# A change to a kernel

A Trainium2 kernel in raw Bass. Each change is traced through the code before it is run; then its result is given, and at the end why.

## The inputs

From the reference program:

~~~python
kernel_name = 'mk_gnn_ffn_d1_gnn_r8_1d9767'
~~~

The reference program's inputs, by name, type and shape:

~~~text
x: float32 [1250, 768]
src: int32 [40000]
dst: int32 [40000]
L0_gnn_W1: float32 [768, 768]
L0_gnn_a_src1: float32 [8, 96]
L0_gnn_a_dst1: float32 [8, 96]
L0_gnn_b1: float32 [768]
L0_gnn_W2: float32 [768, 768]
L0_gnn_a_src2: float32 [1, 768]
L0_gnn_a_dst2: float32 [1, 768]
L0_gnn_b2: float32 [768]
L0_ffn_phi: float32 [64, 16, 768]
L0_ffn_ln_g: float32 [64, 768]
L0_ffn_ln_b: float32 [64, 768]
L0_ffn_w1: float32 [64, 768, 1536]
L0_ffn_b1: float32 [64, 1536]
L0_ffn_w2: float32 [64, 1536, 768]
L0_ffn_b2: float32 [64, 768]
~~~

## The kernel

This version passes the check below. Parts that the changes do not touch are left out, as marked.

~~~python
from contextlib import ExitStack
import concourse.bass as bass
from concourse import mybir
from concourse.alu_op_type import AluOpType as ALU
F32 = mybir.dt.float32
BF16 = mybir.dt.bfloat16
F16 = mybir.dt.float16
U16 = mybir.dt.uint16
I32 = mybir.dt.int32
ACT = mybir.ActivationFunctionType
AX_X = mybir.AxisListType.X
RMAX = bass.bass_isa.ReduceOp.max
NODES = 1250
NP = 125
NT = NODES // NP
D = 768
KD = D // 128
HALF = D // 2
HEADS = 8
HC = D // HEADS
EDGES = 40000
NGROUP = 40
ECH = EDGES // NGROUP // NP
WIN = 50
NWIN = NODES // WIN
SLOPE = 0.2
NO_EDGE = -1e30
MAX_FLOOR = -1e20
EPS_LN = 1e-5
EPS_PHI = 1e-6
EPS_Z = 1e-16
NEXP = 64
PSLOT = 16
SLOTS = NEXP * PSLOT
ST = SLOTS // 128
GE = NEXP // ST
HID = 2 * D
KH = HID // 128
RING = 12
RW = HID
class Chain:
    def __init__(self, eng, sem):
        self.eng, self.sem, self.n, self.base, self.turn = eng, sem, 0, 0, 0
    def step(self, ins):
        ins.then_inc(self.sem, 1)
        self.n += 1
        self.eng.wait_ge(self.sem, self.turn + self.base + self.n)
    def enter(self, i, per):
        self.start, self.per, self.turn = self.n, per, i * per
    def leave(self, count):
        assert self.n - self.start == self.per, (self.n - self.start, self.per)
        self.n, self.turn = self.start, 0
        if isinstance(count, int):
            self.n += count * self.per
        else:
            self.base = count * self.per
def gnn_ffn(nc, x, src, dst, W1, a_src1, a_dst1, b1, W2, a_src2, a_dst2, b2,
            phi, ln_g, ln_b, w1, fb1, w2, fb2, out):
    with ExitStack() as ctx:
        WORDS = 53200
        arena = ctx.enter_context(nc.sbuf_tensor("arena", [128, WORDS], F32))
        ps = ctx.enter_context(nc.psum_tensor("ps", [128, 8, 512], F32))
        def sem(name):
            return ctx.enter_context(nc.semaphore(name))
        def at(off, *shape, parts=128, dtype=F32):
            n = 1
            for s in shape:
                n *= s
            size = 2 if dtype in (BF16, F16, U16) else 4
            words = (n * size + 3) // 4
            assert off + words <= WORDS, (off, words)
            v = arena[0:parts, off:off + words]
            if dtype != F32:
                v = v.bitcast(dtype)
            v = v[:, 0:n]
            if len(shape) == 2:
                v = v.rearrange("p (a b) -> p a b", b=shape[1])
            elif len(shape) == 3:
                v = v.rearrange("p (a b c) -> p a b c", b=shape[1], c=shape[2])
            elif len(shape) == 4:
                v = v.rearrange("p (a b c d) -> p a b c d", b=shape[1], c=shape[2], d=shape[3])
            return v
        H1 = at(0, NT, HEADS, HC + 1, parts=NP)
        CNT_OFF = 7760
        CNT3 = at(CNT_OFF, NT, NODES + WIN, parts=NP, dtype=U16)
        ALS_OFF = CNT_OFF + 6500
        ALS = at(ALS_OFF, HEADS, NODES, parts=NP)
        ALS2 = at(ALS_OFF + 6200, NODES, parts=NP)
        E_OFF = ALS_OFF + 10000
        X = at(E_OFF, NT, D, parts=NP)
        H2 = at(E_OFF, NT, D + 1, parts=NP)
        F_OFF = E_OFF + 7690
        NEGC = at(F_OFF, NODES, parts=NP, dtype=BF16)
        NEGS = at(F_OFF + 625, NT, NODES, parts=NP, dtype=BF16)
        neg_dram = nc.dram_tensor("neg_dram", (NT, NP, NODES), BF16, kind="Internal").ap()
        G_OFF = F_OFF + 6875
        W1A = at(G_OFF, KD, 2, HALF + 8)
        W2A = at(G_OFF, KD, 2, HALF + 1)
        WK = G_OFF + 4704
        TR = [at(WK + 1250 * r, NODES, parts=NP) for r in range(4)]
        TS = [at(F_OFF + 1875 + 1250 * r, NODES, parts=NP) for r in range(2)]
        PR = [at(WK + 5000, NT, NP, parts=NP), at(F_OFF + 4375, NT, NP, parts=NP)]
# ... lines 103 to 105 left out
        SM = WK + 8536
        IDENT = at(SM, 128)
        ALD = at(SM + 128, NT, HEADS, parts=NP)
        ALD2 = at(SM + 208, NT, parts=NP)
        M0 = at(SM + 218, HEADS, parts=NP)
        TN = at(SM + 226, HEADS, parts=NP)
        NM = at(SM + 234, HEADS, parts=NP)
        NL = at(SM + 320, HEADS, parts=NP)
        ALU8 = at(SM + 328, NT, HEADS, parts=NP)
        ALU8B = at(SM + 408, NT, parts=NP)
        RZ = at(SM + 242, HEADS, parts=NP)
        ALSN = [at(SM + 250 + 8 * s, HEADS, parts=NP) for s in range(2)]
        MV = at(SM + 266, NT, 2, parts=NP)
# ... lines 119 to 121 left out
        STD = at(SM + 286, NT, parts=NP)
        RSTD = at(SM + 296, NT, parts=NP)
        XH = [at(WK + 768 * s, D, parts=NP) for s in range(2)]
        XT = [at(WK + 1536 + 750 * s, KD, NP) for s in range(2)]
        AVEC = [at(WK + 3036 + 768 * s, 2, HALF) for s in range(2)]
        BST = at(WK + 4600, NT, 2, 6, parts=NP)
        SRCI = at(F_OFF, NGROUP, ECH, parts=NP, dtype=I32)
        DSTI = at(F_OFF + 320, NGROUP, ECH, parts=NP, dtype=I32)
        SRCF = at(F_OFF + 640, NGROUP * ECH, parts=NP)
        DSTF = at(F_OFF + 960, NGROUP, ECH, parts=NP)
        TA = at(F_OFF + 1280, NGROUP * ECH, parts=NP)
        KEYB = at(F_OFF + 1600, NGROUP * ECH, parts=NP)
        KEYA = at(F_OFF + 1920, NGROUP, ECH, parts=NP)
        KEY = at(F_OFF + 2240, NGROUP, ECH, parts=NP)
        TD = at(F_OFF + 2560, NGROUP, ECH, parts=NP)
        MK = at(F_OFF + 2880, NGROUP, ECH, parts=NP)
        GST = at(F_OFF + 3200, 2, NGROUP, parts=NP)
        GAR = at(F_OFF + 3280, 2, NGROUP, parts=NP)
        SPAN = at(F_OFF + 3360, NGROUP, parts=NP)
        FLG = at(F_OFF + 3400, 2, parts=NP)
        D0 = at(F_OFF + 3404, NGROUP, parts=NP)
        D0I = at(F_OFF + 3444, NGROUP, parts=NP, dtype=I32)
        WPI = at(F_OFF + 3484, 1, parts=NP, dtype=I32)
        IOI = at(F_OFF + 3500, NT * WIN, parts=NP, dtype=I32)
        IOB = at(F_OFF + 4000, 128, parts=NP, dtype=F16)
        IOK = at(F_OFF + 4064, NT * WIN, parts=NP, dtype=F16)
        OHR = 4
        OB = [at(F_OFF + 4320 + 64 * r, 128, parts=NP, dtype=F16) for r in range(OHR)]
        OK = [at(F_OFF + 4576 + 250 * r, NT * WIN, parts=NP, dtype=F16) for r in range(OHR)]
        CF = [at(WK + 1250 * r, NT, NP, parts=NP) for r in range(2)]
        AW = [at(768 * r, 2, HALF) for r in range(2)]
        AW2 = [at(WK + 6250, 2, HALF), at(WK + 5000, 2, HALF)]
        EL = at(WK + 5000, D, parts=NP)
        PHR = at(ALS_OFF, ST, D)
        B2R = at(WK + 7768, D, parts=NP)
        X2 = at(0, NT, D, parts=NP)
        CT_OFF = 7760
        CT = at(CT_OFF, ST, NODES)
        XH2_OFF = CT_OFF + 10000
        XH2 = at(XH2_OFF, NT, D + 1, parts=NP)
        L_OFF = XH2_OFF + 7690
        L = at(L_OFF, NT, SLOTS, parts=NP)
        PHT_OFF = L_OFF + 10240
        PHT = at(PHT_OFF, KD, SLOTS)
        XGT = at(PHT_OFF, KD, SLOTS)
        CM_OFF = PHT_OFF + 6144
        CMB = at(CM_OFF, SLOTS, parts=NP)
        PRE_OFF = CM_OFF + 1024
        GT = at(PRE_OFF, KD, NEXP)
        BT = at(PRE_OFF + 384, KD, NEXP)
        FB2T = at(PRE_OFF + 768, KD, NEXP)
        FB1T = at(PRE_OFF + 1152, KH, NEXP)
        FW = PRE_OFF + 1920
        XC = [at(FW + 768 * s, D, parts=NP) for s in range(2)]
        XCT = [at(FW + 1536 + 750 * s, KD, NP) for s in range(2)]
        XSW = at(FW, D)
        LC = [at(FW + 3040, SLOTS, parts=NP), at(FW + 5988, SLOTS, parts=NP)]
        CC = [at(FW + 4064, SLOTS, parts=NP), at(CM_OFF, SLOTS, parts=NP)]
        DIAG = at(FW + 3040, ST, 128)
        DC = [at(FW + 1536, NT, 128, parts=NP), at(FW + 2816, NT, 128, parts=NP)]
        SM2 = FW + 5088
        assert SM2 + 900 + SLOTS <= SM, (SM2, SM)
        CMX = at(SM2, ST, NT)
        CMN = at(SM2 + 80, ST)
        ONES = at(SM2 + 230, 128)
        NRM = at(SM2 + 360, KD, PSLOT)
        NRR = at(SM2 + 456, KD, PSLOT)
        RM = [at(SM2 + 580 + s, 1, parts=NP) for s in range(2)]
        RS = [at(SM2 + 582 + s, 1, parts=NP) for s in range(2)]
        RI = [at(SM2 + 584 + s, 1, parts=NP) for s in range(2)]
        CSI = at(SM2 + 555, 1)
        SST = at(SM2 + 556, 2, 6)
        SMV = at(SM2 + 568, 2)
        SSD = at(SM2 + 570, 1)
        SRD = at(SM2 + 571, 1)
        SQ = [at(FW, SLOTS), at(FW + 1024, SLOTS)]
        LDP = [at(FW + 2048, D, parts=NEXP), at(FW + 2816, D, parts=NEXP), at(FW + 3584, D, parts=NEXP)]
        LDB = at(L_OFF, HID, parts=NEXP)
        ring_off = [XH2_OFF + RW * s for s in range(11)] + [FW + 2816]
        RG = [at(o, RW) for o in ring_off]
        EW = FW
        CTC = at(EW, NODES)
        YT = at(EW + 1250, KD, 128)
        YS = at(EW + 2018, D)
        HB = at(EW + 4360, KH, PSLOT)
        HT = at(EW + 4552, KH, PSLOT)
        assert EW + 4744 <= SM
        L1_STEPS = 2 * HEADS + 7
        def PST(k, n, bank):
            v = ps[:, bank:min(bank + 3, 8), :].rearrange("p a (b n) -> p (a b) n", n=128)
            return v[:, k:k + n, 0:NP]
        def PSW(bank, n, width=128):
            return ps[:, bank:bank + 2, :].rearrange("p a (b n) -> p (a b) n", n=128)[:, 0:n, 0:width]
        x_in = sem("x_in"); w1_in = sem("w1_in"); avec_in = sem("avec_in"); edges_in = sem("edges_in")
# ... lines 216 to 246 left out
        w_in = [sem(f"w_in{s}") for s in range(RING)]
        w_used = sem("w_used"); hb_ready = sem("hb_ready"); h_ready = sem("h_ready")
        yT_ready = sem("yT_ready"); y_psum = sem("y_psum"); y_ready = sem("y_ready"); ctc_ready = sem("ctc_ready")
        part_psum = sem("part_psum"); part_added = sem("part_added"); out_done = sem("out_done")
# ... lines 251 to 253 left out
        def _(sp):
            for v, a in ((SRCI, src), (DSTI, dst)):
                sp.dma_start(v, a.rearrange("(g p j) -> p g j", p=NP, j=ECH)).then_inc(edges_in, 16)
            for v, a in zip(AVEC, (a_src1, a_dst1)):
                sp.dma_start(v.rearrange("p f c -> p (f c)"), a.rearrange("h c -> (h c)")[None, :].to_broadcast([128, D])).then_inc(avec_in, 16)
            for k in range(KD):
                sp.dma_start(W1A[:, k, :, 0:HALF], W1[128 * k:128 * k + 128, :].rearrange("p (f c) -> p f c", f=2)).then_inc(w1_in, 16)
            for i in range(NT):
                sp.dma_start(X[:, i, :], x[NP * i:NP * i + NP, :]).then_inc(x_in, 16)
            sp.dma_start(B1R, b1[None, :].to_broadcast([NP, D])).then_inc(b1row_in, 16)
            sp.wait_ge(h1_psum, NT)
            for k in range(KD):
                sp.dma_start(W2A[:, k, :, 0:HALF], W2[128 * k:128 * k + 128, :].rearrange("p (f c) -> p f c", f=2)).then_inc(w2_in, 16)
            for v, a in zip(AVEC, (a_src2, a_dst2)):
                sp.dma_start(v.rearrange("p f c -> p (f c)"), a[0:1, :].to_broadcast([128, D])).then_inc(avec2_in, 16)
            with sp.Fori(0, NT // 2) as t:
                for s in range(2):
                    sp.wait_ge(neg_ready, t * 2 + (s + 1) + 1)
                    sp.dma_start(neg_dram[bass.ds(t * 2 + s, 1)].rearrange("o p n -> p (o n)"), NEGS[:, bass.ds(t * 2 + s, 1), :].rearrange("p o n -> p (o n)")).then_inc(neg_saved, 16)
            sp.wait_ge(neg_saved, 16 * NT)
            with sp.Fori(0, NT) as i:
                sp.wait_ge(masked, i * HEADS + 1)
                sp.dma_start(NEGC, neg_dram[bass.ds(i, 1)].rearrange("o p n -> p (o n)")).then_inc(neg_in, 16)
            sp.wait_ge(masked, NT * HEADS + 1)
            sp.dma_start(NEGC, neg_dram[0]).then_inc(neg2_in, 16)
            sp.wait_ge(o_psum, NT * HEADS + 2)
            for i in range(NT):
                sp.dma_start(X2[:, i, :], x[NP * i:NP * i + NP, :]).then_inc(x_again, 16)
            sp.dma_start(PHR, phi.rearrange("n p d -> (n p) d").rearrange("(t q) d -> q t d", q=128)).then_inc(phi_in, 16)
            sp.wait_ge(o1_ready, NT + 1)
            sp.dma_start(B2R, b2[None, :].to_broadcast([NP, D])).then_inc(b2row_in, 16)
            with sp.Fori(1, NT) as i:
                sp.wait_ge(masked2, i)
                sp.dma_start(NEGC, neg_dram[bass.ds(i, 1)].rearrange("o p n -> p (o n)")).then_inc(neg2_in, 16)
            sp.wait_ge(x2_ready, NT + 2)
            for v, a in zip(LDP, (ln_g, ln_b, fb2)):
                sp.dma_start(v, a).then_inc(par_in, 16)
            sp.dma_start(LDB, fb1).then_inc(par_in, 16)
            with sp.Fori(0, NEXP) as e:
                for s in range(RING):
                    sp.wait_ge(w_used, e * RING + (s + 1))
                    if s < KD:
                        rows = w1[bass.ds(e, 1), 128 * s:128 * s + 128, :].rearrange("o p h -> (o p) h")
                        sp.dma_start(RG[s], rows).then_inc(w_in[s], 16)
                    else:
                        k = 2 * (s - KD)
                        rows = w2[bass.ds(e, 1), 128 * k:128 * k + 256, :].rearrange("o (j p) d -> p (o j) d", p=128)
                        sp.dma_start(RG[s].rearrange("p (j d) -> p j d", j=2), rows).then_inc(w_in[s], 16)
            for i in range(NT):
                sp.wait_ge(part_added, NT * (ST - 1) + i + 3)
                sp.dma_start(out[NP * i:NP * i + NP, :], X2[:, i, :]).then_inc(out_done, 16)
            sp.wait_ge(out_done, 16 * NT)
        @block.gpsimd
        def _(pool):
            g = nc.gpsimd
            c = Chain(pool, pool_c)
            c.step(g.memset(IDENT, 0.0))
            g.affine_select(out=IDENT, in_=IDENT, compare_op=ALU.not_equal, fill=1.0, base=0,
                            pattern=[[-1, 128]], channel_multiplier=1).then_inc(ident_ready, 1)
            g.iota(IOI, pattern=[[1, NT * WIN]], base=1, channel_multiplier=0).then_inc(iota_ready, 1)
            g.memset(at(CNT_OFF, NT * (NODES + WIN) // 2, parts=NP), 0.0).then_inc(cnt_zero, 1)
            pool.wait_ge(span_ready, 2)
            g.partition_all_reduce(GAR.rearrange("p a b -> p (a b)"), GST.rearrange("p a b -> p (a b)"), NP, RMAX).then_inc(span_all, 1)
            pool.wait_ge(wa_ready, 2 * KD)
            g.memset(H1[:, :, :, HC:HC + 1], 1.0).then_inc(h1_ones, 1)
            pool.sem_inc(summed, 2)
            with pool.Fori(0, NT) as i:
                for h in range(HEADS):
                    pool.wait_ge(upper_ready, i * HEADS + (h + 1))
                    g.tensor_tensor(TR[h % 4], TR[h % 4], TS[h % 2], ALU.add).then_inc(summed, 1)
            pool.wait_ge(h2_stored, NT + 1)
            g.memset(H2[:, :, D:D + 1], 1.0).then_inc(h2_ones, 1)
            pool.wait_ge(x_again, 16 * NT)
            pool.wait_ge(b2row_in, 16)
            for i in range(NT):
                g.tensor_tensor(X2[:, i, :], X2[:, i, :], B2R, ALU.add).then_inc(xb_ready, 1)
                if i == 0:
                    pool.sem_inc(summed2, 2)
            with pool.Fori(0, NT // 2) as t:
                for s in range(2):
                    pool.wait_ge(upper2_ready, t * 2 + (s + 1))
                    g.tensor_tensor(TR[s], TR[s], TS[s], ALU.add).then_inc(summed2, 1)
            pool.wait_ge(phT_psum, ST)
            pool.wait_ge(x2_ready, NT + 2)
            g.memset(ONES, 1.0).then_inc(ones_ready, 1)
            g.memset(XH2[:, :, D:D + 1], 1.0).then_inc(ones_ready, 1)
            pool.sem_inc(xh2_stored, 2)
            pool.sem_inc(l_stored, 2)
            with pool.Fori(0, NT // 2) as t:
                for s in range(2):
                    pool.wait_ge(xc_ready, t * 2 + (s + 1))
                    g.tensor_copy(XH2[:, bass.ds(t * 2 + s, 1), 0:D].rearrange("p o d -> p (o d)"), XC[s]).then_inc(xh2_stored, 1)
                for s in range(2):
                    pool.wait_ge(lc_ready, t * 2 + (s + 3))
                    g.tensor_copy(L[:, bass.ds(t * 2 + s, 1), :].rearrange("p o d -> p (o d)"), LC[s]).then_inc(l_stored, 1)
            pool.wait_ge(xg_ready, ST + 1)
            pool.wait_ge(cT_stored, NT + 1)
            with pool.Fori(0, ST) as gr:
                pool.wait_ge(part_psum, gr * NT + 1)
                g.tensor_copy(CTC, CT[:, bass.ds(gr, 1), :].rearrange("p o n -> p (o n)")).then_inc(ctc_ready, 1)
        @block.scalar
        def _(act):
# ... lines 356 to 361 left out
            with act.Fori(0, NT // 2) as t:
                for s in range(2):
                    act.wait_ge(xT_psum, t * 2 + (s + 1) + 1)
                    a.copy(XT[s][:, 0:3, :], ps[:, 2 * s, 0:375].rearrange("p (a b) -> p a b", b=NP))
                    a.copy(XT[s][:, 3:6, :], ps[:, 2 * s + 1, 0:375].rearrange("p (a b) -> p a b", b=NP)).then_inc(xT_ready, 1)
                for s in range(2):
                    act.wait_ge(h1_psum, t * 2 + (s + 1))
# ... lines 369 to 385 left out
            with act.Fori(0, NT) as i:
                def upper(h):
                    act.wait_ge(masked, i * HEADS + (h + 1) + 1)
                    act.wait_ge(summed, i * HEADS + (h + 1))
                    a.activation(TS[h % 2], TR[h % 4], ACT.Relu, scale=(1 - SLOPE) / SLOPE,
                                 bias=ALU8[:, bass.ds(i, 1), h:h + 1].rearrange("p a b -> p (a b)")).then_inc(upper_ready, 1)
# ... lines 392 to 407 left out
                a.copy(ALD2[:, bass.ds(i, 1)], ps[0:NP, 4, HALF:HALF + 1])
                a.copy(ALS2N[:, bass.ds(i, 1)], ps[0:NP, 3, HALF:HALF + 1]).then_inc(h2_stored, 1)
            act.wait_ge(als2_psum, 1)
            a.copy(ALS2.rearrange("p (a n) -> p a n", n=NP), PST(0, NT, 0)[0:NP]).then_inc(als2_stored, 1)
            act.wait_ge(ald2_scaled, 1)
            with act.Fori(0, NT // 2) as t:
# ... lines 414 to 424 left out
            for s in range(ST):
                act.wait_ge(phT_psum, s + 1)
                a.copy(PHT[:, :, 128 * s:128 * s + 128], PSW(2 * (s % 2), KD)).then_inc(phT_stored, 1)
            act.wait_ge(par_psum, 1)
            for q, w in enumerate((GT, BT, FB2T)):
                a.copy(w, ps[:, 4 + q, 0:KD * NEXP].rearrange("p (k n) -> p k n", n=NEXP))
            act.wait_ge(par_psum, 2)
            a.copy(FB1T[:, 0:8, :], ps[:, 0, :].rearrange("p (k n) -> p k n", n=NEXP))
            a.copy(FB1T[:, 8:12, :], ps[:, 1, 0:4 * NEXP].rearrange("p (k n) -> p k n", n=NEXP)).then_inc(par_stored, 1)
            act.wait_ge(nrm_ready, 1)
            a.activation(NRM, NRM, ACT.Sqrt).then_inc(nrs_ready, 1)
# ... lines 436 to 438 left out
            with act.Fori(0, NT // 2) as t:
# ... lines 440 to 444 left out
                for s in range(2):
                    act.wait_ge(l_psum, t * 2 + (s + 1))
                    act.wait_ge(l_stored, t * 2 + (s + 1))
                    act.wait_ge(lT_psum, t * 2 + (s + 1))
                    a.copy(LC[s].rearrange("p (a n) -> p a n", n=512), ps[0:NP, 2 + 2 * s:4 + 2 * s, :]).then_inc(lc_ready, 1)
                    act.wait_ge(rm_ready, t * 2 + (s + 1))
                    act.wait_ge(cT_psum, t * 2 + (s + 1))
                    a.activation(CC[s], LC[s], ACT.Exp, bias=RM[s], accum_out=RS[s]).then_inc(ce_ready, 1)
                for s in range(2):
                    act.wait_ge(cT_psum, t * 2 + (s + 3))
                    a.copy(CT[:, :, bass.ds((t * 2 + s) * NP, NP)], PSW(6, ST, NP)).then_inc(cT_stored, 1)
            act.wait_ge(cmb_psum, 1)
            a.copy(CMB.rearrange("p (a n) -> p a n", n=512), ps[0:NP, 4:6, :]).then_inc(cmb_stored, 1)
            def disp(s, p):
                act.wait_ge(ds_ready, s + 1)
                a.activation(DC[p], DC[p], ACT.Exp).then_inc(dexp_ready, 1)
            def spread(s):
                act.wait_ge(xsv_ready, s + 1)
                a.activation(SSD, SSD, ACT.Sqrt).then_inc(xstd_ready, 1)
            def body(t, more):
                disp(2 * t + 1, 1)
                spread(2 * t)
                if more:
                    disp(2 * t + 2, 0)
                spread(2 * t + 1)
# ... lines 470 to 473 left out
            with act.Fori(0, ST) as gr:
                with act.Fori(0, GE) as q:
                    act.wait_ge(hb_ready, gr * GE + q + 1)
                    a.activation(HT, HB, ACT.Gelu).then_inc(h_ready, 1)
                act.wait_ge(y_psum, gr + 2)
                a.copy(YS.rearrange("p (f d) -> p f d", f=2), ps[:, 2:4, 0:HALF]).then_inc(y_ready, 1)
        @block.vector
        def _(dve):
# ... lines 482 to 576 left out
            def shift(al, j, done):
                c.step(v.tensor_scalar(TN[:, j:j + 1], M0[:, j:j + 1], 1 / SLOPE, al, ALU.mult, ALU.add))
                c.step(v.scalar_tensor_tensor(out=NM[:, j:j + 1], in0=TN[:, j:j + 1], scalar=SLOPE, in1=TN[:, j:j + 1],
                                              op0=ALU.mult, op1=ALU.max))
                v.scalar_tensor_tensor(out=NL[:, j:j + 1], in0=al, scalar=SLOPE, in1=NM[:, j:j + 1],
                                       op0=ALU.mult, op1=ALU.subtract).then_inc(done, 1)
# ... lines 583 to 585 left out
                def mask(h):
                    if h == 0:
                        dve.wait_ge(neg_in, i * 16 + 16)
                    dve.wait_ge(eT_psum, i * HEADS + (h + 1))
                    dve.sem_inc(slot_taken, 1)
                    v.tensor_tensor_reduce(out=TR[h % 4], in0=NEGC, in1=ALS[:, h, :], scale=SLOPE, scalar=MAX_FLOOR,
                                           op0=ALU.add, op1=ALU.max, accum_out=M0[:, h:h + 1]).then_inc(masked, 1)
                    dve.wait_ge(masked, i * HEADS + (h + 1) + 1)
                    shift(ALD[:, bass.ds(i, 1), h:h + 1].rearrange("p a b -> p (a b)"), h, shift_ready)
# ... lines 595 to 622 left out
            def mask2(i, s):
                dve.wait_ge(neg2_in, i * 16 + 16)
                dve.wait_ge(als2_stored, 1)
                dve.sem_inc(slot_taken, 1)
                v.tensor_tensor_reduce(out=TR[s], in0=NEGC, in1=ALS2, scale=SLOPE, scalar=MAX_FLOOR,
                                       op0=ALU.add, op1=ALU.max, accum_out=M0[:, s:s + 1]).then_inc(masked2, 1)
                dve.wait_ge(masked2, i + 1)
                shift(ALD2[:, bass.ds(i, 1)], s, shift2_ready)
            def weights2(i, s):
                dve.wait_ge(eT2_psum, i + 1)
                v.tensor_tensor(PR[s], PST(0, NT, 0)[0:NP], CNT3[:, :, bass.ds(i * NP, NP)], ALU.mult).then_inc(p2_ready, 1)
# ... lines 634 to 646 left out
            def body2(t, i, more):
                c.enter(t, 2 * 6 + (2 * 2 if more else 0))
                for s in range(2):
                    weights2(i + s, s)
                for s in range(2):
                    if more:
                        mask2(i + (2 + s), s)
                for s in range(2):
                    finish2(i + s, s)
# ... lines 656 to 709 left out
            def less(s, p):
                dve.wait_ge(xs_psum, s + 1)
                v.tensor_tensor(DC[p], L[:, :, bass.ds(s * 128, 128)],
                                CMB[:, bass.ds(s * 128, 128)].unsqueeze(1).to_broadcast([NP, NT, 128]), ALU.add).then_inc(ds_ready, 1)
# ... lines 714 to 728 left out
            def gain(s, p):
                dve.wait_ge(xsT_psum, s + 2)
                xg = XGT[:, :, bass.ds(s * 128, 128)].rearrange("p k (n q) -> p k n q", q=PSLOT)
                c.step(v.tensor_tensor(xg, PSW(4 + 2 * p, KD).rearrange("p k (n q) -> p k n q", q=PSLOT),
                                       GT[:, :, bass.ds(s * GE, GE)].unsqueeze(3).to_broadcast([128, KD, GE, PSLOT]), ALU.mult))
                v.tensor_tensor(xg, xg, BT[:, :, bass.ds(s * GE, GE)].unsqueeze(3).to_broadcast([128, KD, GE, PSLOT]),
                                ALU.add).then_inc(xg_ready, 1)
            def body3(t, a, more):
                c.enter(t, 2 * 7)
                less(a + 1, 1)
                inputs(a, 0)
                gain(a, 0)
                if more:
                    less(a + 2, 0)
                inputs(a + 1, 1)
                gain(a + 1, 1)
# ... lines 745 to 752 left out
            with dve.Fori(0, ST) as gr:
                with dve.Fori(0, GE) as q:
                    e = gr * GE + q
                    dve.wait_ge(w_used, e * RING + (RING + KD))
                    v.tensor_tensor(HB, ps[:, 0, 0:KH * PSLOT].rearrange("p (k n) -> p k n", n=PSLOT),
                                    FB1T[:, :, bass.ds(e, 1)].to_broadcast([128, KH, PSLOT]), ALU.add).then_inc(hb_ready, 1)
                    dve.wait_ge(w_used, e * RING + 2 * RING)
                    dve.wait_ge(y_psum, gr + 1)
                    v.tensor_tensor(YT[:, :, bass.ds(q * PSLOT, PSLOT)], ps[:, 1, 0:KD * PSLOT].rearrange("p (k n) -> p k n", n=PSLOT),
                                    FB2T[:, :, bass.ds(e, 1)].to_broadcast([128, KD, PSLOT]), ALU.add).then_inc(yT_ready, 1)
                for m in range(NT):
                    dve.wait_ge(part_psum, gr * NT + (m + 2))
                    xm = X2[:, m, :].rearrange("p (f d) -> p f d", f=2)
                    v.tensor_tensor(xm, ps[0:NP, 4 + 2 * (m % 2):6 + 2 * (m % 2), 0:HALF], xm, ALU.add).then_inc(part_added, 1)
        @block.tensor
        def _(pe):
# ... lines 769 to 816 left out
                def turn(h):
                    pe.wait_ge(e_ready, i * HEADS + (h + 1))
                    if h >= 2:
                        pe.wait_ge(p_ready, i * HEADS + (h - 1))
                    else:
                        pe.wait_ge(h2_stored, i + 1)
                    for k in range(NT):
                        last = m.transpose(PST(k, 1, 3 * (h % 2))[0:NP, 0, :], TR[h % 4][:, NP * k:NP * k + NP], IDENT[0:NP, 0:NP])
                    last.then_inc(eT_psum, 1)
# ... lines 826 to 851 left out
            def turn2(i, s):
                pe.wait_ge(e2_ready, i + 1)
                pe.wait_ge(p2_ready, i + 1)
                for k in range(NT):
                    last = m.transpose(PST(k, 1, 0)[0:NP, 0, :], TR[s][:, NP * k:NP * k + NP], IDENT[0:NP, 0:NP])
                last.then_inc(eT2_psum, 1)
            def gather2(i, s):
                pe.wait_ge(p2_ready, i + 2)
                pe.wait_ge(x2_ready, i + 1)
                for f in range(2):
                    for k in range(NT):
                        last = m.matmul(ps[0:NP, 3 + 2 * s + f, 0:HALF + f], PR[s][:, k, :], H2[:, k, f * HALF:f * HALF + HALF + f],
                                        start=(k == 0), stop=(k == NT - 1))
                last.then_inc(o2_psum, 1)
            def body(i, more):
                turn2(i + 1, 1)
                gather2(i, 0)
                if more:
                    turn2(i + 2, 0)
                gather2(i + 1, 1)
# ... lines 872 to 885 left out
            pe.wait_ge(par_in, 64)
            for q in range(3):
# ... lines 888 to 891 left out
            for k in range(KH):
                last = m.transpose(ps[:, k // 8, NEXP * (k % 8):NEXP * (k % 8) + NEXP], LDB[:, 128 * k:128 * k + 128], IDENT[0:NEXP, 0:NEXP])
# ... lines 894 to 934 left out
            def sums(s, p):
                pe.wait_ge(dexp_ready, s + 1)
                pe.wait_ge(xs_ready, s + 1)
                for f in range(2):
                    for k in range(NT):
                        last = m.matmul(ps[:, 2 * p + f, 0:HALF + f], DC[p][:, k, :], XH2[:, k, f * HALF:f * HALF + HALF + f],
                                        start=(k == 0), stop=(k == NT - 1))
                last.then_inc(xs_psum, 1)
            def flip(s, p):
                pe.wait_ge(xs_ready, s + 3)
                pe.wait_ge(xg_ready, s + 1)
                for k in range(KD):
                    last = m.transpose(PSW(4 + 2 * p, KD)[:, k, :], XSW[:, 128 * k:128 * k + 128], IDENT)
                last.then_inc(xsT_psum, 1)
            def body(s, more):
                sums(s + 1, 1)
                flip(s, 0)
                if more:
                    sums(s + 2, 0)
                flip(s + 1, 1)
# ... lines 955 to 961 left out
            pe.sem_inc(w_used, RING)
            pe.sem_inc(y_psum, 1)
            pe.sem_inc(yT_ready, 1)
            pe.sem_inc(part_psum, 1)
            pe.sem_inc(part_added, 2)
            with pe.Fori(0, ST) as gr:
                with pe.Fori(0, GE) as q:
                    e = gr * GE + q
                    for s in range(KD):
                        pe.wait_ge(w_in[s], e * 16 + 16)
                        for j in range(KH):
                            last = m.matmul(ps[:, 0, PSLOT * j:PSLOT * j + PSLOT], RG[s][:, 128 * j:128 * j + 128], XGT[:, s, bass.ds(e * PSLOT, PSLOT)],
                                            start=(s == 0 and j == 0), stop=(s == KD - 1), skip_group_check=True)
                        last.then_inc(w_used, 1)
                    pe.wait_ge(h_ready, e + 1)
                    pe.wait_ge(yT_ready, e + 1)
                    for s in range(KD, RING):
                        pe.wait_ge(w_in[s], e * 16 + 16)
                        for j in range(2):
                            k = 2 * (s - KD) + j
                            for d in range(KD):
                                last = m.matmul(ps[:, 1, PSLOT * d:PSLOT * d + PSLOT], RG[s][:, D * j + 128 * d:D * j + 128 * d + 128], HT[:, k, :],
                                                start=(k == 0 and d == 0), stop=(k == KH - 1), skip_group_check=True)
                        last.then_inc(w_used, 1)
                pe.wait_ge(yT_ready, gr * GE + (GE + 1))
                for k in range(KD):
                    last = m.transpose(ps[:, 2 + k // 3, 128 * (k % 3):128 * (k % 3) + 128], YT[:, k, :], IDENT)
                last.then_inc(y_psum, 1)
                pe.wait_ge(y_ready, gr + 1)
                pe.wait_ge(ctc_ready, gr + 1)
                for i in range(NT):
                    pe.wait_ge(part_added, gr * NT + (i + 1))
                    for f in range(2):
                        last = m.matmul(ps[0:NP, 4 + 2 * (i % 2) + f, 0:HALF], CTC[:, NP * i:NP * i + NP], YS[:, f * HALF:f * HALF + HALF], start=True, stop=True)
                    last.then_inc(part_psum, 1)
_INS = ["x", "src", "dst", "L0_gnn_W1", "L0_gnn_a_src1", "L0_gnn_a_dst1", "L0_gnn_b1", "L0_gnn_W2", "L0_gnn_a_src2",
        "L0_gnn_a_dst2", "L0_gnn_b2", "L0_ffn_phi", "L0_ffn_ln_g", "L0_ffn_ln_b", "L0_ffn_w1", "L0_ffn_b1",
        "L0_ffn_w2", "L0_ffn_b2"]
_OUTS = [((NODES, D), "float32")]
def kernel(**inputs):
# ... lines 1002 to 1007 left out
    for name in _INS:
        a = _np.ascontiguousarray(inputs[name])
        arrays[f"in_{name}_dram"] = a
        args.append(nc.dram_tensor(f"in_{name}_dram", a.shape, _mybir.dt.from_np(a.dtype), kind="ExternalInput").ap())
    for i, (shape, dtype) in enumerate(_OUTS):
        dt = _mybir.dt.from_np(_np.dtype(dtype))
        args.append(nc.dram_tensor(f"out_{i}_dram", shape, dt, kind="ExternalOutput").ap())
# ... lines 1015 to 1018 left out
~~~

## The check

Each version is built for the chip and then run in the instruction-level simulator with its race detector on. The run must end, and the outputs must be finite and agree with the reference within bounds. A version can fail by a data race, a semaphore race, a deadlock, NaN or inf, wrong values, a read of memory that it has not written, or a refusal by the build. The simulator fills memory that was never written with NaN and refuses most reads of bytes that still belong to an earlier tile. The race detector takes semaphore waits and drains, with what follows from them, as order. Queue order serves between TensorE's matmuls and transposes, except in the row-tile case below; on another engine it does not order a compute instruction's write after an earlier compute instruction's read, whatever the distance. It also counts as data races, when nothing orders them, two engines on one PSUM bank and 32-partition quadrant, reads included; two matmuls from different row tiles of one tiling mode into one bank and quadrant; and two Pool instructions in which different Q7 cores both read or both write the same 16 partitions, the cores being counted from each operand's start partition. A wait on an engine's compute instruction covers its earlier compute instructions. Most reads of SBUF or PSUM bytes last written under another tensor's name are refused, padding included.

## Change 1, to the kernel above

~~~diff
--- before.py
+++ after.py
@@ -36,8 +36,13 @@
 GE = NEXP // ST
 HID = 2 * D
 KH = HID // 128
-RING = 12
-RW = HID
+QUAD = 4
+SUB = GE // QUAD
+RING = 3
+RW = QUAD * HID
+USES = KD * SUB
+PADDED = 3 * PSLOT
+NPB = 3
 class Chain:
     def __init__(self, eng, sem):
         self.eng, self.sem, self.n, self.base, self.turn = eng, sem, 0, 0, 0
@@ -161,7 +166,8 @@
         XH2 = at(XH2_OFF, NT, D + 1, parts=NP)
         L_OFF = XH2_OFF + 7690
         L = at(L_OFF, NT, SLOTS, parts=NP)
-        PHT_OFF = L_OFF + 10240
+        PHT_OFF = XH2_OFF + RING * RW
+        assert PHT_OFF >= L_OFF + NT * SLOTS
         PHT = at(PHT_OFF, KD, SLOTS)
         XGT = at(PHT_OFF, KD, SLOTS)
         CM_OFF = PHT_OFF + 6144
@@ -169,9 +175,8 @@
         PRE_OFF = CM_OFF + 1024
         GT = at(PRE_OFF, KD, NEXP)
         BT = at(PRE_OFF + 384, KD, NEXP)
-        FB2T = at(PRE_OFF + 768, KD, NEXP)
-        FB1T = at(PRE_OFF + 1152, KH, NEXP)
-        FW = PRE_OFF + 1920
+        FB1T = at(PRE_OFF + 768, KH, NEXP)
+        FW = PRE_OFF + 1536
         XC = [at(FW + 768 * s, D, parts=NP) for s in range(2)]
         XCT = [at(FW + 1536 + 750 * s, KD, NP) for s in range(2)]
         XSW = at(FW, D)
@@ -195,23 +200,29 @@
         SSD = at(SM2 + 570, 1)
         SRD = at(SM2 + 571, 1)
         SQ = [at(FW, SLOTS), at(FW + 1024, SLOTS)]
-        LDP = [at(FW + 2048, D, parts=NEXP), at(FW + 2816, D, parts=NEXP), at(FW + 3584, D, parts=NEXP)]
+        LDP = [at(FW + 2048, D, parts=NEXP), at(FW + 2816, D, parts=NEXP)]
         LDB = at(L_OFF, HID, parts=NEXP)
-        ring_off = [XH2_OFF + RW * s for s in range(11)] + [FW + 2816]
-        RG = [at(o, RW) for o in ring_off]
-        EW = FW
-        CTC = at(EW, NODES)
-        YT = at(EW + 1250, KD, 128)
-        YS = at(EW + 2018, D)
-        HB = at(EW + 4360, KH, PSLOT)
-        HT = at(EW + 4552, KH, PSLOT)
-        assert EW + 4744 <= SM
+        RG = [at(XH2_OFF + RW * s, QUAD, HID) for s in range(RING)]
+        CTC = at(CM_OFF, NODES)
+        XGS = at(FW - 128, KD, QUAD, PADDED)
+        HTS = at(FW + 1024, KH, QUAD, PADDED)
+        HS = at(FW + 3328, HID)
+        HB = at(FW + 4864, KH, 128)
+        YS = at(SM + 128, D)
+        B2G = at(FW + 6400, D)
+        assert CM_OFF + NODES <= PRE_OFF + 768 and FW + 7168 <= SM
         L1_STEPS = 2 * HEADS + 7
         def PST(k, n, bank):
             v = ps[:, bank:min(bank + 3, 8), :].rearrange("p a (b n) -> p (a b) n", n=128)
             return v[:, k:k + n, 0:NP]
         def PSW(bank, n, width=128):
             return ps[:, bank:bank + 2, :].rearrange("p a (b n) -> p (a b) n", n=128)[:, 0:n, 0:width]
+        def pairs(v, k):
+            return v.rearrange("p (c n j) -> p c j n", j=2, n=128)[:, k // 2, k % 2, :]
+        def w1_done(g):
+            return RING + USES if isinstance(g, int) and g == 0 else g * (2 * USES) + RING
+        def w2_done(g):
+            return RING + 2 * ST * USES if isinstance(g, int) and g == ST - 1 else g * (2 * USES) + (RING + 3 * USES)
         x_in = sem("x_in"); w1_in = sem("w1_in"); avec_in = sem("avec_in"); edges_in = sem("edges_in")
         b1row_in = sem("b1row_in"); w2_in = sem("w2_in"); avec2_in = sem("avec2_in"); x_again = sem("x_again")
         b2row_in = sem("b2row_in"); phi_in = sem("phi_in"); par_in = sem("par_in"); fb1_in = sem("fb1_in")
@@ -245,8 +256,9 @@
         ds_ready = sem("ds_ready"); dexp_ready = sem("dexp_ready"); xs_psum = sem("xs_psum"); xsv_ready = sem("xsv_ready")
         xstd_ready = sem("xstd_ready"); xs_ready = sem("xs_ready"); xsT_psum = sem("xsT_psum"); xg_ready = sem("xg_ready")
         w_in = [sem(f"w_in{s}") for s in range(RING)]
-        w_used = sem("w_used"); hb_ready = sem("hb_ready"); h_ready = sem("h_ready")
-        yT_ready = sem("yT_ready"); y_psum = sem("y_psum"); y_ready = sem("y_ready"); ctc_ready = sem("ctc_ready")
+        w_used = sem("w_used"); xgs_zero = sem("xgs_zero"); xgs_ready = sem("xgs_ready"); hs_ready = sem("hs_ready")
+        hT_psum = sem("hT_psum"); hb_ready = sem("hb_ready"); h_ready = sem("h_ready"); ys_ready = sem("ys_ready")
+        b2g_in = sem("b2g_in"); ctc_ready = sem("ctc_ready")
         part_psum = sem("part_psum"); part_added = sem("part_added"); out_done = sem("out_done")
         nodes = "(i p) d -> p i d"
         block = ctx.enter_context(nc.Block())
@@ -286,21 +298,35 @@
                 sp.wait_ge(masked2, i)
                 sp.dma_start(NEGC, neg_dram[bass.ds(i, 1)].rearrange("o p n -> p (o n)")).then_inc(neg2_in, 16)
             sp.wait_ge(x2_ready, NT + 2)
-            for v, a in zip(LDP, (ln_g, ln_b, fb2)):
+            for v, a in zip(LDP, (ln_g, ln_b)):
                 sp.dma_start(v, a).then_inc(par_in, 16)
             sp.dma_start(LDB, fb1).then_inc(par_in, 16)
-            with sp.Fori(0, NEXP) as e:
-                for s in range(RING):
-                    sp.wait_ge(w_used, e * RING + (s + 1))
-                    if s < KD:
-                        rows = w1[bass.ds(e, 1), 128 * s:128 * s + 128, :].rearrange("o p h -> (o p) h")
-                        sp.dma_start(RG[s], rows).then_inc(w_in[s], 16)
-                    else:
-                        k = 2 * (s - KD)
-                        rows = w2[bass.ds(e, 1), 128 * k:128 * k + 256, :].rearrange("o (j p) d -> p (o j) d", p=128)
-                        sp.dma_start(RG[s].rearrange("p (j d) -> p j d", j=2), rows).then_inc(w_in[s], 16)
+            def fetch(weights, g, phase):
+                for u in range(USES):
+                    k, b, slot = u // SUB, u % SUB, u % RING
+                    sp.wait_ge(w_used, phase * USES + (u + 1))
+                    for q in range(0, QUAD, 2):
+                        e = g * GE + (SUB * q + b)
+                        if weights is w1:
+                            rows = w1[bass.ds(e, 2, step=SUB), 128 * k:128 * k + 128, :].rearrange("q p h -> p q h")
+                        else:
+                            rows = w2[bass.ds(e, 2, step=SUB), 256 * k:256 * k + 256, :].rearrange("q (p j) d -> p q (j d)", j=2)
+                        sp.dma_start(RG[slot][:, q:q + 2, :], rows).then_inc(w_in[slot], 16)
+            def fetch_b2(g):
+                sp.wait_ge(ys_ready, g + 1)
+                for e in range(GE):
+                    sp.dma_start(B2G[PSLOT * e:PSLOT * e + PSLOT, :], fb2[bass.ds(g * GE + e, 1), :].to_broadcast([PSLOT, D])).then_inc(b2g_in, 16)
+            with sp.Fori(0, 1) as t:
+                fetch(w1, t, t)
+            with sp.Fori(0, ST - 1) as t:
+                fetch(w1, t + 1, t * 2 + 1)
+                fetch_b2(t)
+                fetch(w2, t, t * 2 + 2)
+            with sp.Fori(ST - 1, ST) as t:
+                fetch_b2(t)
+                fetch(w2, t, t * 2 + 1)
             for i in range(NT):
-                sp.wait_ge(part_added, NT * (ST - 1) + i + 3)
+                sp.wait_ge(part_added, 2 * NT * (ST - 1) + 2 * i + 2 + NPB)
                 sp.dma_start(out[NP * i:NP * i + NP, :], X2[:, i, :]).then_inc(out_done, 16)
             sp.wait_ge(out_done, 16 * NT)
         @block.gpsimd
@@ -348,9 +374,25 @@
                     g.tensor_copy(L[:, bass.ds(t * 2 + s, 1), :].rearrange("p o d -> p (o d)"), LC[s]).then_inc(l_stored, 1)
             pool.wait_ge(xg_ready, ST + 1)
             pool.wait_ge(cT_stored, NT + 1)
-            with pool.Fori(0, ST) as gr:
-                pool.wait_ge(part_psum, gr * NT + 1)
-                g.tensor_copy(CTC, CT[:, bass.ds(gr, 1), :].rearrange("p o n -> p (o n)")).then_inc(ctc_ready, 1)
+            for v in (XGS, HTS):
+                g.memset(v.rearrange("p k q c -> p (k q) c")[:, :, PSLOT:2 * PSLOT], 0.0).then_inc(xgs_zero, 1)
+            def spaced(i):
+                for b in range(SUB):
+                    g.tensor_copy(XGS[:, :, :, 2 * PSLOT * b:2 * PSLOT * b + PSLOT],
+                                  XGT[:, :, bass.ds(i * 128, 128)].rearrange("p k (q b r) -> p k q b r", b=SUB, r=PSLOT)[:, :, :, b, :]).then_inc(xgs_ready, 1)
+            def weights(i):
+                g.tensor_copy(CTC, CT[:, bass.ds(i, 1), :].rearrange("p o n -> p (o n)")).then_inc(ctc_ready, 1)
+            spaced(0)
+            weights(0)
+            pool.wait_ge(w_used, w1_done(0))
+            spaced(1)
+            with pool.Fori(2, ST) as i:
+                pool.wait_ge(w_used, (i - 1) * (2 * USES) + RING)
+                spaced(i)
+                pool.wait_ge(part_psum, (i - 1) * (2 * NT) + 1)
+                weights(i - 1)
+            pool.wait_ge(part_psum, (ST - 1) * (2 * NT) + 1)
+            weights(ST - 1)
         @block.scalar
         def _(act):
             a = nc.scalar
@@ -426,7 +468,7 @@
                 act.wait_ge(phT_psum, s + 1)
                 a.copy(PHT[:, :, 128 * s:128 * s + 128], PSW(2 * (s % 2), KD)).then_inc(phT_stored, 1)
             act.wait_ge(par_psum, 1)
-            for q, w in enumerate((GT, BT, FB2T)):
+            for q, w in enumerate((GT, BT)):
                 a.copy(w, ps[:, 4 + q, 0:KD * NEXP].rearrange("p (k n) -> p k n", n=NEXP))
             act.wait_ge(par_psum, 2)
             a.copy(FB1T[:, 0:8, :], ps[:, 0, :].rearrange("p (k n) -> p k n", n=NEXP))
@@ -471,12 +513,23 @@
             with act.Fori(0, ST // 2 - 1) as t:
                 body(t, True)
             body(ST // 2 - 1, False)
-            with act.Fori(0, ST) as gr:
-                with act.Fori(0, GE) as q:
-                    act.wait_ge(hb_ready, gr * GE + q + 1)
-                    a.activation(HT, HB, ACT.Gelu).then_inc(h_ready, 1)
-                act.wait_ge(y_psum, gr + 2)
-                a.copy(YS.rearrange("p (f d) -> p f d", f=2), ps[:, 2:4, 0:HALF]).then_inc(y_ready, 1)
+            act.wait_ge(xgs_zero, 2)
+            act.sem_inc(hs_ready, 1)
+            act.sem_inc(h_ready, 1)
+            def hidden(g):
+                act.wait_ge(w_used, w1_done(g))
+                act.wait_ge(hT_psum, g + 1)
+                a.copy(HS.rearrange("p (j n) -> p j n", n=512), ps[:, 0:3, :]).then_inc(hs_ready, 1)
+                act.wait_ge(hb_ready, g + 2)
+                if not isinstance(g, int):
+                    act.wait_ge(w_used, g * (2 * USES) + (RING + USES))
+                for b in range(SUB):
+                    last = a.activation(HTS.rearrange("p k q c -> p (k q) c")[:, :, 2 * PSLOT * b:2 * PSLOT * b + PSLOT],
+                                        HB.rearrange("p k (q b r) -> p (k q) b r", b=SUB, r=PSLOT)[:, :, b, :], ACT.Gelu)
+                last.then_inc(h_ready, 1)
+            hidden(0)
+            with act.Fori(1, ST) as g:
+                hidden(g)
         @block.vector
         def _(dve):
             v = nc.vector
@@ -750,20 +803,35 @@
             c.leave(ST // 2 - 1)
             body3(0, ST - 2, False)
             dve.wait_ge(xg_ready, ST + 1)
-            with dve.Fori(0, ST) as gr:
-                with dve.Fori(0, GE) as q:
-                    e = gr * GE + q
-                    dve.wait_ge(w_used, e * RING + (RING + KD))
-                    v.tensor_tensor(HB, ps[:, 0, 0:KH * PSLOT].rearrange("p (k n) -> p k n", n=PSLOT),
-                                    FB1T[:, :, bass.ds(e, 1)].to_broadcast([128, KH, PSLOT]), ALU.add).then_inc(hb_ready, 1)
-                    dve.wait_ge(w_used, e * RING + 2 * RING)
-                    dve.wait_ge(y_psum, gr + 1)
-                    v.tensor_tensor(YT[:, :, bass.ds(q * PSLOT, PSLOT)], ps[:, 1, 0:KD * PSLOT].rearrange("p (k n) -> p k n", n=PSLOT),
-                                    FB2T[:, :, bass.ds(e, 1)].to_broadcast([128, KD, PSLOT]), ALU.add).then_inc(yT_ready, 1)
-                for m in range(NT):
-                    dve.wait_ge(part_psum, gr * NT + (m + 2))
-                    xm = X2[:, m, :].rearrange("p (f d) -> p f d", f=2)
-                    v.tensor_tensor(xm, ps[0:NP, 4 + 2 * (m % 2):6 + 2 * (m % 2), 0:HALF], xm, ALU.add).then_inc(part_added, 1)
+            dve.sem_inc(hb_ready, 1)
+            dve.sem_inc(ys_ready, 1)
+            dve.sem_inc(part_added, NPB)
+            def hidden(g):
+                dve.wait_ge(hT_psum, g + 2)
+                dve.wait_ge(h_ready, g + 1)
+                v.tensor_tensor(HB.rearrange("p k (e r) -> p k e r", r=PSLOT),
+                                ps[:, 5:8, :].rearrange("p a (b e r) -> p (a b) e r", e=GE, r=PSLOT),
+                                FB1T[:, :, bass.ds(g * GE, GE)].unsqueeze(3).to_broadcast([128, KH, GE, PSLOT]), ALU.add).then_inc(hb_ready, 1)
+            def results(g):
+                dve.wait_ge(w_used, w2_done(g))
+                dve.wait_ge(b2g_in, g * (16 * GE) + 16 * GE)
+                dve.wait_ge(part_psum, g * (2 * NT) + 1)
+                v.tensor_tensor(YS.rearrange("p (f d) -> p f d", f=2), ps[:, 3:5, 0:HALF], B2G.rearrange("p (f d) -> p f d", f=2),
+                                ALU.add).then_inc(ys_ready, 1)
+            def onto(g):
+                for n in range(2 * NT):
+                    dve.wait_ge(part_psum, g * (2 * NT) + (n + 2))
+                    xm = X2[:, n // 2, HALF * (n % 2):HALF * (n % 2) + HALF]
+                    v.tensor_tensor(xm, ps[0:NP, 5 + n % NPB, 0:HALF], xm, ALU.add).then_inc(part_added, 1)
+            with dve.Fori(0, 2) as t:
+                hidden(t)
+            with dve.Fori(0, ST - 2) as t:
+                results(t)
+                onto(t)
+                hidden(t + 2)
+            for g in range(ST - 2, ST):
+                results(g)
+                onto(g)
         @block.tensor
         def _(pe):
             m = nc.tensor
@@ -883,14 +951,14 @@
                 for k in range(KD):
                     last = m.transpose(PSW(2 * (s % 2), KD)[:, k, :], PHR[:, s, 128 * k:128 * k + 128], IDENT)
                 last.then_inc(phT_psum, 1)
-            pe.wait_ge(par_in, 64)
-            for q in range(3):
+            pe.wait_ge(par_in, 48)
+            for q in range(2):
                 for k in range(KD):
                     last = m.transpose(ps[:, 4 + q, NEXP * k:NEXP * k + NEXP], LDP[q][:, 128 * k:128 * k + 128], IDENT[0:NEXP, 0:NEXP])
             last.then_inc(par_psum, 1)
             pe.wait_ge(phT_stored, ST)
             for k in range(KH):
-                last = m.transpose(ps[:, k // 8, NEXP * (k % 8):NEXP * (k % 8) + NEXP], LDB[:, 128 * k:128 * k + 128], IDENT[0:NEXP, 0:NEXP])
+                last = m.transpose(ps[:, k // 8, NEXP * (k % 8):NEXP * (k % 8) + NEXP], pairs(LDB, k), IDENT[0:NEXP, 0:NEXP])
             last.then_inc(par_psum, 1)
             pe.wait_ge(par_stored, 1)
             pe.wait_ge(phn_ready, KD)
@@ -959,41 +1027,63 @@
                 body(t * 2, True)
             body(ST - 2, False)
             pe.wait_ge(xg_ready, ST + 1)
+            pe.wait_ge(xgs_zero, 2)
+            for free in (hT_psum, part_psum):
+                pe.sem_inc(free, 1)
             pe.sem_inc(w_used, RING)
-            pe.sem_inc(y_psum, 1)
-            pe.sem_inc(yT_ready, 1)
-            pe.sem_inc(part_psum, 1)
-            pe.sem_inc(part_added, 2)
-            with pe.Fori(0, ST) as gr:
-                with pe.Fori(0, GE) as q:
-                    e = gr * GE + q
-                    for s in range(KD):
-                        pe.wait_ge(w_in[s], e * 16 + 16)
-                        for j in range(KH):
-                            last = m.matmul(ps[:, 0, PSLOT * j:PSLOT * j + PSLOT], RG[s][:, 128 * j:128 * j + 128], XGT[:, s, bass.ds(e * PSLOT, PSLOT)],
-                                            start=(s == 0 and j == 0), stop=(s == KD - 1), skip_group_check=True)
-                        last.then_inc(w_used, 1)
-                    pe.wait_ge(h_ready, e + 1)
-                    pe.wait_ge(yT_ready, e + 1)
-                    for s in range(KD, RING):
-                        pe.wait_ge(w_in[s], e * 16 + 16)
-                        for j in range(2):
-                            k = 2 * (s - KD) + j
-                            for d in range(KD):
-                                last = m.matmul(ps[:, 1, PSLOT * d:PSLOT * d + PSLOT], RG[s][:, D * j + 128 * d:D * j + 128 * d + 128], HT[:, k, :],
-                                                start=(k == 0 and d == 0), stop=(k == KH - 1), skip_group_check=True)
-                        last.then_inc(w_used, 1)
-                pe.wait_ge(yT_ready, gr * GE + (GE + 1))
-                for k in range(KD):
-                    last = m.transpose(ps[:, 2 + k // 3, 128 * (k % 3):128 * (k % 3) + 128], YT[:, k, :], IDENT)
-                last.then_inc(y_psum, 1)
-                pe.wait_ge(y_ready, gr + 1)
-                pe.wait_ge(ctc_ready, gr + 1)
-                for i in range(NT):
-                    pe.wait_ge(part_added, gr * NT + (i + 1))
-                    for f in range(2):
-                        last = m.matmul(ps[0:NP, 4 + 2 * (i % 2) + f, 0:HALF], CTC[:, NP * i:NP * i + NP], YS[:, f * HALF:f * HALF + HALF], start=True, stop=True)
-                    last.then_inc(part_psum, 1)
+            def up(g, phase):
+                pe.wait_ge(xgs_ready, g * SUB + SUB)
+                pe.wait_ge(hs_ready, g + 1)
+                for u in range(USES):
+                    k, b, slot = u // SUB, u % SUB, u % RING
+                    pe.wait_ge(w_in[slot], phase * (32 * USES // RING) + 32 * (u // RING + 1))
+                    for j in range(HID // 512):
+                        for q in range(QUAD):
+                            last = m.matmul(ps[32 * q:32 * q + 32, j, :], XGS[:, k, q, PSLOT * b:PSLOT * b + 32],
+                                            RG[slot][:, q, 512 * j:512 * j + 512], start=(u == 0), stop=(u == USES - 1), skip_group_check=True)
+                    last.then_inc(w_used, 1)
+            def turn_h(g):
+                pe.wait_ge(hs_ready, g + 2)
+                pe.wait_ge(hb_ready, g + 1)
+                for k in range(KH):
+                    last = m.transpose(ps[:, 5 + k // 4, 128 * (k % 4):128 * (k % 4) + 128], pairs(HS, k), IDENT)
+                last.then_inc(hT_psum, 1)
+            def down(g, phase):
+                pe.wait_ge(h_ready, g + 2)
+                pe.wait_ge(ys_ready, g + 1)
+                for u in range(USES):
+                    k, b, slot = u // SUB, u % SUB, u % RING
+                    pe.wait_ge(w_in[slot], phase * (32 * USES // RING) + 32 * (u // RING + 1))
+                    for j in range(2):
+                        for f in range(2):
+                            for q in range(QUAD):
+                                last = m.matmul(ps[32 * q:32 * q + 32, 3 + f, 0:HALF], HTS[:, 2 * k + j, q, PSLOT * b:PSLOT * b + 32],
+                                                RG[slot][:, q, D * j + HALF * f:D * j + HALF * f + HALF],
+                                                start=(u == 0 and j == 0), stop=(u == USES - 1 and j == 1), skip_group_check=True)
+                    last.then_inc(w_used, 1)
+            def combine(g):
+                pe.wait_ge(ys_ready, g + 2)
+                pe.wait_ge(ctc_ready, g + 1)
+                for n in range(2 * NT):
+                    i, f = n // 2, n % 2
+                    pe.wait_ge(part_added, g * (2 * NT) + (n + 1))
+                    m.matmul(ps[0:NP, 5 + n % NPB, 0:HALF], CTC[:, NP * i:NP * i + NP], YS[:, f * HALF:f * HALF + HALF],
+                             start=True, stop=True).then_inc(part_psum, 1)
+            with pe.Fori(0, 2) as t:
+                up(t, t)
+                turn_h(t)
+            with pe.Fori(0, 1) as t:
+                down(t, t + 2)
+            with pe.Fori(0, ST - 2) as t:
+                up(t + 2, t * 2 + 3)
+                combine(t)
+                pe.wait_ge(part_added, t * (2 * NT) + (2 * NT + NPB))
+                turn_h(t + 2)
+                down(t + 1, t * 2 + 4)
+            with pe.Fori(ST - 2, ST - 1) as t:
+                combine(t)
+                down(t + 1, t * 2 + 3)
+                combine(t + 1)
 _INS = ["x", "src", "dst", "L0_gnn_W1", "L0_gnn_a_src1", "L0_gnn_a_dst1", "L0_gnn_b1", "L0_gnn_W2", "L0_gnn_a_src2",
         "L0_gnn_a_dst2", "L0_gnn_b2", "L0_ffn_phi", "L0_ffn_ln_g", "L0_ffn_ln_b", "L0_ffn_w1", "L0_ffn_b1",
         "L0_ffn_w2", "L0_ffn_b2"]
~~~

### Trace

1. The diff, in order.
- Constants: QUAD=4, SUB=2, RING=3, RW=6144, USES=12, PADDED=48, NPB=3.
- Layout: PHT moves past the three ring slots. FB2T goes, FB1T moves to `PRE_OFF + 768`, and FW becomes `PRE_OFF + 1536`. New buffers are XGS, HTS, HS and B2G; CTC, HB and YS move.
- Helpers: `pairs`, `w1_done`, `w2_done`. New semaphores, such as xgs_ready, hs_ready, hT_psum, ys_ready and b2g_in.
- sync: parameter loads lose fb2; `fetch` and `fetch_b2`; output wait.
- gpsimd: two memsets, `spaced`, `weights`.
- scalar: `hidden` copies banks 0-2 to HS, then Gelu into HTS.
- vector: `hidden` (banks 5-7, FB1T), `results` (banks 3-4, B2G), `onto` (banks 5-7).
- tensor: `par_in` 48, paired LDB transposes, `up`, `turn_h`, `down`, `combine`.

2. Offsets in words. XH2_OFF=17760, L_OFF=25450, and L ends at 35690. PHT_OFF=17760+18432=36192, so the first assert holds. CM_OFF=42336, PRE_OFF=43360, FW=44896. On the other side WK=43529 and SM=52065. `SM2 + 900 + SLOTS` = 49984+1924 = 51908, below SM. FW+7168=52064, below SM by one word. YS spans 52193 to 52961, inside 53200. IDENT ends at 52193, so YS leaves it whole.

3. Do the FFN buffers overlap each other? CTC is 42336-43586, over CMB and the start of GT; both are dead once `xg_ready` reaches ST+1, which Pool awaits. HTS is 45920-48224, HS 48224-49760, HB 49760-51296, B2G 51296-52064. XGS holds 6*4*48=1152 words from FW-128: 44768-45920. FB1T holds 12*64=768 words from 44128: 44128-44896. The last 128 words of FB1T, 44768-44896, are also the first 128 of XGS. These are `FB1T[:, 10:12, :]`, since 640/64=10. The asserts check only CTC and the upper end, so the overlap builds.

4. Are those XGS words actually written? They are k=0 with q=0, q=1 and the first 32 columns of q=2. The memset covers columns 16-31 of each 48; `spaced` with b=0 writes 0-15 and with b=1 writes 32-47. All 128 are overwritten. Is FB1T still live? Vector `hidden(g)` reads `FB1T[:, :, bass.ds(g * GE, GE)]` for all twelve k and every g up to 7. It is live throughout, so the biases for k=10 and 11 are replaced by zeros and layer-normed inputs.

5. Is the overlap at least ordered? For `spaced(0)`: tensor `up(0)` waits `xgs_ready` 2, then `turn_h(0)` raises hT_psum to 2, then vector `hidden(0)` reads. That write precedes the read, ordered but with wrong content. For `spaced(1)`: Pool waits only `w_used` >= w1_done(0)=3+12=15, the last matmul of `up(0)`. Vector `hidden(0)` waits `hT_psum` 2 and `h_ready` 1. hT_psum 2 follows hs_ready 2, which itself follows w_used 15. Pool therefore may write once w_used is 15, while Vector reads later on an independent branch. `spaced(1)` has no wait on hb_ready, h_ready or hT_psum. Nor is there a path from the Pool write forward to `hidden(0)`: `up(1)` needs xgs_ready 4, but `hidden(0)` needs only `turn_h(0)`, issued before `up(1)`. Neither order is enforced. For g=0 the read covers experts 0-7 of k=10: words 44768-44775, which are columns 0-7 of XGS k=0, q=0, written by b=0. This is an unordered read and write of the same bytes.

6. A middle trip: i=3 in Pool waits w_used 2*24+3=51, the end of `up(2)`. Vector `hidden(2)` awaits hT_psum 4 from `turn_h(2)`, later than `up(2)` and unordered with `spaced(3)`. It reads experts 16-23 of k=10, words 44784-44791, the memset columns 16-23; for k=11, expert 16 sits at word 64+16=80 of XGS, which is q=1 column 32, written by b=1. The race recurs.

7. Remaining semaphore arithmetic. w_used starts at 3 and gains 12 per phase, in the order u0,u1,d0,u2,d1 and so on. `spaced(2)` waits 27 = 3+24. Scalar `hidden(1)` waits 39 = 3+36, after d0; g=7 waits 183 = 3+180, after d6. `w2_done(0)`=39, `w2_done(7)`=195=3+192. sync `fetch` phases are w1 at 0, then 2t+1 and 2t+2, then 15, matching the tensor phases. Each slot takes four uses per phase, two DMAs each: 128 per phase, as `32 * USES // RING` says. A slot's next DMAs wait on w_used, so counts from two uses do not mix.

8. Could PSUM banks collide? `up` uses 0-2 and waits hs_ready g+1, after the scalar copy. `down` uses 3-4 and waits ys_ready g+1, after `results(g-1)`. `turn_h` and `combine` share 5-7. `combine(0)` at n=0 needs only part_added 1, met by the initial 3, but its ys_ready 2 comes from `results(0)`, behind `hidden(1)` on Vector, so that read is covered. `combine(7)` n=0 waits 141 while bank 5's previous user needs 142; ys_ready 9 follows all of `onto(6)` and closes it. The four `up` matmuls of one bank go to different 32-partition quadrants with full 128 rows, so they are column tiles, and the first starts each quadrant's group; the Trainium skill says zero regions are per bank and quadrant.

9. Could it hang first? `hidden(2)` on Vector follows `onto(0)`, needing `combine(0)`, which PE issues before `turn_h(2)`. Scalar `hidden(2)` needs w_used 63, after `down(1)`, which itself needs h_ready 3 from scalar `hidden(1)`. No cycle. The final output wait is 145+2i, equal to 3+140+2i+2.

10. Other data paths. `pairs` on both LDB and HS gives hidden index 256c+2n+j, and w2 rows `(p j)` match it. XGS columns 16b to 16b+32 put expert 2q+b in its own half of the 32 rows. B2G and the w_in waits guard their reads. Legality of `bass.ds(..., step=SUB)` rests on the builder and shows no conflict here.

11. Forecast. The only fault is XGS over FB1T. It gives wrong biases on every schedule, and in addition the `spaced(1)` write against the `hidden(0)` read has no order. The detector should meet that pair during the run, before outputs are compared. A data race is expected first; wrong values are the runner-up.

Verdict before the run: it fails with a data race (chance of passing: 3 in 100).

### Result

The version failed with a data race.

~~~text
RaceCondition: Single-core race (core 0)
READ(arena) without proper synchronization with prior op WRITE(arena) which is Pool instruction #151, but this READ is only synchronized with Pool instructions through #149.
Prior Instruction I-846 :  PL TensorCopy wait:S[w_used]>=15 out=[dt.float32@arena_set+44768:[[53200, 128], [48, 24], [1, 16]]] in=[dt.float32@arena_set+36320:[[53200, 128], [1024, 6], [32, 4], [1, 16]]]  update:S[xgs_ready]++1
Current Instruction I-2995 : DVE TensorTensor out=[dt.float32@arena_set+49760:[[53200, 128], [1, 1536]]] in=[dt.float32@ps_set+2560:[[4096, 128], [1, 1536]], dt.float32@arena_set:R[DVE_tmp_3002][[53200, 128], [64, 12], [1, 8], [0, 16]]] op=AluOpType.add  update:S[hb_ready]++1
~~~

## Trying a fix

Steps 3 and 5 found this: I-846 is `spaced(1)` with b=0 (wait 15, input 36320 = 36192+128), writing `XGS` from 44768; I-2995 is `hidden(0)` reading `FB1T`. `XGS` needs dead bytes; exchanging `BT` and `FB1T` supplies them, since `xg_ready` retires `BT`.

~~~diff
--- before.py
+++ after.py
@@ -175,6 +175,6 @@
         PRE_OFF = CM_OFF + 1024
         GT = at(PRE_OFF, KD, NEXP)
-        BT = at(PRE_OFF + 384, KD, NEXP)
-        FB1T = at(PRE_OFF + 768, KH, NEXP)
+        FB1T = at(PRE_OFF + 384, KH, NEXP)
+        BT = at(PRE_OFF + 1152, KD, NEXP)
         FW = PRE_OFF + 1536
         XC = [at(FW + 768 * s, D, parts=NP) for s in range(2)]
@@ -211,5 +211,5 @@
         YS = at(SM + 128, D)
         B2G = at(FW + 6400, D)
-        assert CM_OFF + NODES <= PRE_OFF + 768 and FW + 7168 <= SM
+        assert CM_OFF + NODES <= PRE_OFF + 384 and PRE_OFF + 1152 <= FW - 128 and FW + 7168 <= SM
         L1_STEPS = 2 * HEADS + 7
         def PST(k, n, bank):
~~~

`FB1T` now spans 43744-44512, clear of `CTC`, ending at 43586, and `XGS`, starting at 44768. `BT` spans 44512-44896; its tail lies under `XGS`, but Pool waits for `xg_ready` ST+1 before the memset. No total grows. The remaining risk is a hidden race, for example of `B2G` or `YS` with a tile from a left-out line, or a builder refusal; the printed counts agree, so a pass is likely. Chance of passing: 85 in 100.

The patched version passed the check.

The run confirms the repair in the simulator; the patched version was not run on a chip. The patch cures the fault: `XGS` now covers the end of `BT`, which is dead by then, and no wait is added. It gives up nothing of the change. The new assert repeats the offsets of `FB1T` and `XGS` as written-out numbers: it would refuse an `FW` below `PRE_OFF + 1280`, but not a move of either buffer made in its own line alone. With `FB1T` back at `PRE_OFF + 768` it would still hold. The printed lines show no other place to mend.

## Why change 1 failed

The rule, from the check, is that conflicting accesses on two engines need an order made by waits or drains. Here order alone would not do: a buffer may lie over another only once the last reader of the old content is done, and the biases are read for every group.

Before the change `FB1T` ended exactly at `FW`. The FFN buffers lay from `FW` up, except eleven ring slots that ended at 34656, far below `FB1T`, so none of them lay over it.

A chip would be harmed: the `XGS` memset and `spaced(0)` already destroy `FB1T` words before the first read, whatever the timing.

The trace in hindsight. The forecast of the trace was right: step 3 found the shared words and step 5 the exact pair. The result settles that the race is met first. The wrong biases of step 4 follow from the code but no run shows them, and neither does one show the recurrence in step 6. The patched version removes the overlap behind both. Step 10 left the legality of `bass.ds(..., step=SUB)` to the builder; the failing and the patched version were both built and run, which settles that doubt for the build.

To carry over. When a change packs new buffers into an arena by offset, compute each one's start and end against every neighbour still being read, especially one placed at a negative offset such as `FW - 128`. An overlap is sound only over a buffer whose last use is ordered before the new writer, directly or through other waits.
